# Deeper rotation of the softmax buffers in the attention tower, with the per-head staging blocks shared to make room

A Trainium2 kernel in raw Bass, reviewed for correctness before it was run.

## The reference

~~~python
import numpy as np
import jax
import jax.numpy as jnp
def _softmax(x, axis=-1):
    return jax.nn.softmax(x, axis=axis)
def _gelu(x):
    return jax.nn.gelu(x, approximate=True)
def _silu(x):
    return jax.nn.silu(x)
def _sigmoid(x):
    return jax.nn.sigmoid(x)
def _layernorm(x, axis=-1, eps=1e-05):
    m = jnp.mean(x, axis=axis, keepdims=True)
    v = jnp.var(x, axis=axis, keepdims=True)
    return (x - m) / jnp.sqrt(v + eps)
def _scatter_add(tgt, idx, src, axis=0):
    return tgt.at[idx].add(src)
def _segment_sum(src, seg, n):
    return jax.ops.segment_sum(src, seg, n)
kernel_name = 'mk_vit_tower_d1_tok_img4096_r4_0de3b4'
def setup_inputs(seed: int=0):
    np.random.seed(seed)
    _w = jnp.asarray
    def _rec_inputs():
        import jax
        import jax.numpy as jnp
        _rk = jax.random.key(seed)
        x = -0.00348982 + 0.707501 * jax.random.normal(jax.random.fold_in(_rk, 1), (64, 128, 64, 2), jnp.float32)
        return x
    x = _rec_inputs()
    def _L0_tok_setup():
        import jax, jax.numpy as jnp
        import numpy as np
        H, N, S, CH, LEN = (128, 64, 128, 1, 1024)
        def _s4d_kernel(log_dt, C, B, inv_A_real, A_imag, L):
            dt = jnp.exp(log_dt)
            Cc = C[..., 0] + 1j * C[..., 1]
            Bc = B[..., 0] + 1j * B[..., 1]
            A = -jnp.exp(inv_A_real) + 1j * A_imag
            rep = H // A.shape[0]
            A = jnp.tile(A, (rep, 1))
            Bc = jnp.tile(Bc, (rep, 1))
            dtA = A * dt[:, None]
            Cc = Bc[None, :, :] * Cc
            Cc = Cc * (jnp.exp(dtA) - 1.0) / A
            ell = jnp.arange(L, dtype=jnp.float32)
            V = jnp.exp(dtA[:, :, None] * ell)
            K = 2.0 * jnp.einsum('chn,hnl->chl', Cc, V).real
            return K.astype(jnp.float32)
        key = jax.random.key(seed)
        k1, k2 = jax.random.split(key, 2)
        log_dt = jax.random.uniform(k1, (H,), minval=float(np.log(0.001)), maxval=float(np.log(0.1))).astype(jnp.float32)
        inv_A_real = jnp.full((S, N), float(np.log(0.5)), dtype=jnp.float32)
        A_imag = jnp.tile((np.pi * jnp.arange(N, dtype=jnp.float32))[None, :], (S, 1))
        B = jnp.stack([jnp.ones((S, N), jnp.float32), jnp.zeros((S, N), jnp.float32)], axis=-1)
        C = (jax.random.normal(k2, (CH, H, N, 2)) * 0.5 ** 0.5).astype(jnp.float32)
        return {'log_dt': log_dt, 'C': C, 'B': B, 'inv_A_real': inv_A_real, 'A_imag': A_imag, 'L': LEN}
    _L0_tok_all = _L0_tok_setup()
    _L0_tok_in = {k: v for k, v in _L0_tok_all.items() if k in ('log_dt', 'B', 'inv_A_real', 'A_imag')}
    del _L0_tok_all
    def _L0_attn_setup():
        import jax, jax.numpy as jnp
        import numpy as np
        import math
        HIDDEN = 1024
        N_HEADS = 32
        N_KV_HEADS = 8
        HEAD_DIM = HIDDEN // N_HEADS
        GROUPS = N_HEADS // N_KV_HEADS
        ROPE_THETA = 10000.0
        TOKEN_BUDGET = 128
        INIT_BUDGET = 128
        RECENT_BUDGET = 128
        CHUNK = 16
        B, S = (1, 512)
        def _rotate_half(x):
            x1, x2 = jnp.split(x, 2, axis=-1)
            return jnp.concatenate([-x2, x1], axis=-1)
        def _rope(seq_len, dtype):
            inv_freq = 1.0 / ROPE_THETA ** (jnp.arange(0, HEAD_DIM, 2, dtype=jnp.float32) / HEAD_DIM)
            freqs = jnp.arange(seq_len, dtype=jnp.float32)[:, None] * inv_freq[None, :]
            emb = jnp.concatenate([freqs, freqs], axis=-1)
            return (jnp.cos(emb).astype(dtype), jnp.sin(emb).astype(dtype))
        key = jax.random.key(seed)
        ks = jax.random.split(key, 5)
        sc = 0.02
        return {'hidden_states': jax.random.normal(ks[0], (B, S, HIDDEN), dtype=jnp.float32), 'wq': jax.random.normal(ks[1], (N_HEADS * HEAD_DIM, HIDDEN), dtype=jnp.float32) * sc, 'wk': jax.random.normal(ks[2], (N_KV_HEADS * HEAD_DIM, HIDDEN), dtype=jnp.float32) * sc, 'wv': jax.random.normal(ks[3], (N_KV_HEADS * HEAD_DIM, HIDDEN), dtype=jnp.float32) * sc, 'wo': jax.random.normal(ks[4], (HIDDEN, N_HEADS * HEAD_DIM), dtype=jnp.float32) * sc}
    _L0_attn_all = _L0_attn_setup()
    _L0_attn_in = {k: v for k, v in _L0_attn_all.items() if k in ('wq', 'wk', 'wv', 'wo')}
    del _L0_attn_all
    def _L0_ffn_setup():
        import jax, jax.numpy as jnp
        import numpy as np
        SCALING = 16.0 / 8.0
        GAMMA = 1.0
        EPS = 1e-12
        key = jax.random.key(seed)
        ks = jax.random.split(key, 8)
        B, T, H, O = (4, 512, 1024, 1024)
        E_tot, E_act, r = (16, 4, 8)
        return {'x': jax.random.normal(ks[0], (B, T, H), jnp.float32), 'W_base': jax.random.normal(ks[1], (O, H), jnp.float32) * 0.02, 'b_base': jax.random.normal(ks[2], (O,), jnp.float32) * 0.02, 'lora_A': jax.random.normal(ks[3], (E_tot, r, H), jnp.float32) * 0.02, 'lora_B': jax.random.normal(ks[4], (E_tot, O, r), jnp.float32) * 0.02, 'router_W': jax.random.normal(ks[5], (E_tot, H), jnp.float32) * 0.02, 'router_b': jax.random.normal(ks[6], (E_tot,), jnp.float32) * 0.02, 'domain_prior': jax.random.uniform(ks[7], (E_tot,), jnp.float32), 'active': jnp.arange(E_act, dtype=jnp.int32)}
    _L0_ffn_all = _L0_ffn_setup()
    _L0_ffn_in = {k: v for k, v in _L0_ffn_all.items() if k in ('W_base', 'b_base', 'lora_A', 'lora_B', 'router_W', 'router_b', 'domain_prior', 'active')}
    del _L0_ffn_all
    return {'x': x, 'L0_tok_log_dt': _L0_tok_in['log_dt'], 'L0_tok_B': _L0_tok_in['B'], 'L0_tok_inv_A_real': _L0_tok_in['inv_A_real'], 'L0_tok_A_imag': _L0_tok_in['A_imag'], 'L0_attn_wq': _L0_attn_in['wq'], 'L0_attn_wk': _L0_attn_in['wk'], 'L0_attn_wv': _L0_attn_in['wv'], 'L0_attn_wo': _L0_attn_in['wo'], 'L0_ffn_W_base': _L0_ffn_in['W_base'], 'L0_ffn_b_base': _L0_ffn_in['b_base'], 'L0_ffn_lora_A': _L0_ffn_in['lora_A'], 'L0_ffn_lora_B': _L0_ffn_in['lora_B'], 'L0_ffn_router_W': _L0_ffn_in['router_W'], 'L0_ffn_router_b': _L0_ffn_in['router_b'], 'L0_ffn_domain_prior': _L0_ffn_in['domain_prior'], 'L0_ffn_active': _L0_ffn_in['active']}
def reference(x, L0_tok_log_dt, L0_tok_B, L0_tok_inv_A_real, L0_tok_A_imag, L0_attn_wq, L0_attn_wk, L0_attn_wv, L0_attn_wo, L0_ffn_W_base, L0_ffn_b_base, L0_ffn_lora_A, L0_ffn_lora_B, L0_ffn_router_W, L0_ffn_router_b, L0_ffn_domain_prior, L0_ffn_active):
    import jax
    import jax.numpy as jnp
    def _L0_tok_ref(log_dt, C, B, inv_A_real, A_imag, L):
        import jax, jax.numpy as jnp
        import numpy as np
        H, N, S, CH, LEN = (128, 64, 128, 1, 1024)
        def _s4d_kernel(log_dt, C, B, inv_A_real, A_imag, L):
            dt = jnp.exp(log_dt)
            Cc = C[..., 0] + 1j * C[..., 1]
            Bc = B[..., 0] + 1j * B[..., 1]
            A = -jnp.exp(inv_A_real) + 1j * A_imag
            rep = H // A.shape[0]
            A = jnp.tile(A, (rep, 1))
            Bc = jnp.tile(Bc, (rep, 1))
            dtA = A * dt[:, None]
            Cc = Bc[None, :, :] * Cc
            Cc = Cc * (jnp.exp(dtA) - 1.0) / A
            ell = jnp.arange(L, dtype=jnp.float32)
            V = jnp.exp(dtA[:, :, None] * ell)
            K = 2.0 * jnp.einsum('chn,hnl->chl', Cc, V).real
            return K.astype(jnp.float32)
        return _s4d_kernel(log_dt, C, B, inv_A_real, A_imag, L)
    def _L0_attn_ref(hidden_states, wq, wk, wv, wo):
        import jax, jax.numpy as jnp
        import numpy as np
        import math
        HIDDEN = 1024
        N_HEADS = 32
        N_KV_HEADS = 8
        HEAD_DIM = HIDDEN // N_HEADS
        GROUPS = N_HEADS // N_KV_HEADS
        ROPE_THETA = 10000.0
        TOKEN_BUDGET = 128
        INIT_BUDGET = 128
        RECENT_BUDGET = 128
        CHUNK = 16
        B, S = (1, 512)
        def _rotate_half(x):
            x1, x2 = jnp.split(x, 2, axis=-1)
            return jnp.concatenate([-x2, x1], axis=-1)
        def _rope(seq_len, dtype):
            inv_freq = 1.0 / ROPE_THETA ** (jnp.arange(0, HEAD_DIM, 2, dtype=jnp.float32) / HEAD_DIM)
            freqs = jnp.arange(seq_len, dtype=jnp.float32)[:, None] * inv_freq[None, :]
            emb = jnp.concatenate([freqs, freqs], axis=-1)
            return (jnp.cos(emb).astype(dtype), jnp.sin(emb).astype(dtype))
        b, s, _ = hidden_states.shape
        dtype = hidden_states.dtype
        NEG = jnp.finfo(dtype).min
        q = (hidden_states @ wq.T).reshape(b, s, N_HEADS, HEAD_DIM).transpose(0, 2, 1, 3)
        k = (hidden_states @ wk.T).reshape(b, s, N_KV_HEADS, HEAD_DIM).transpose(0, 2, 1, 3)
        v = (hidden_states @ wv.T).reshape(b, s, N_KV_HEADS, HEAD_DIM).transpose(0, 2, 1, 3)
        cos, sin = _rope(s, dtype)
        q = q * cos[None, None] + _rotate_half(q) * sin[None, None]
        k = k * cos[None, None] + _rotate_half(k) * sin[None, None]
        k = jnp.repeat(k, GROUPS, axis=1)
        v = jnp.repeat(v, GROUPS, axis=1)
        scores = jnp.einsum('bhqd,bhkd->bhqk', q, k) / math.sqrt(HEAD_DIM)
        q_pos = jnp.arange(s)[:, None]
        k_pos = jnp.arange(s)[None, :]
        causal = k_pos <= q_pos
        masked = jnp.where(causal[None, None], scores, NEG)
        pad = -s % CHUNK
        padded = jnp.pad(masked, ((0, 0), (0, 0), (0, 0), (0, pad)), constant_values=NEG)
        n_chunks = (s + pad) // CHUNK
        chunk_max = padded.reshape(b, N_HEADS, s, n_chunks, CHUNK).max(axis=-1)
        k_top = min(max(3, TOKEN_BUDGET // CHUNK), n_chunks)
        _, topk_idx = jax.lax.top_k(chunk_max, k_top)
        chunk_mask = jnp.any(topk_idx[..., None] == jnp.arange(n_chunks), axis=-2)
        tok_mask = jnp.repeat(chunk_mask, CHUNK, axis=-1)[..., :s]
        init_mask = k_pos < INIT_BUDGET
        recent_mask = k_pos > q_pos - RECENT_BUDGET
        allowed = causal[None, None] & (tok_mask | init_mask[None, None] | recent_mask[None, None])
        final = jnp.where(allowed, scores, NEG)
        attn = jax.nn.softmax(final, axis=-1)
        out = jnp.einsum('bhqk,bhkd->bhqd', attn, v)
        out = out.transpose(0, 2, 1, 3).reshape(b, s, N_HEADS * HEAD_DIM)
        return out @ wo.T
    def _L0_ffn_ref(x, W_base, b_base, lora_A, lora_B, router_W, router_b, domain_prior, active):
        import jax, jax.numpy as jnp
        import numpy as np
        SCALING = 16.0 / 8.0
        GAMMA = 1.0
        EPS = 1e-12
        y = jnp.einsum('bth,oh->bto', x, W_base) + b_base
        A = lora_A[active]
        Bm = lora_B[active]
        z = jnp.einsum('bth,erh->bter', x, A)
        contribs = jnp.einsum('bter,eor->bteo', z, Bm) * SCALING
        logits = jnp.einsum('bth,eh->bte', x, router_W) + router_b
        logits = logits[..., active]
        prior = domain_prior[active]
        alpha = jax.nn.softmax(jnp.log(prior + EPS) + logits / GAMMA, axis=-1)
        return y + jnp.einsum('bteo,bte->bto', contribs, alpha)
    h = _L0_tok_ref(L0_tok_log_dt, x, L0_tok_B, L0_tok_inv_A_real, L0_tok_A_imag, 1024)
    h = h + _L0_attn_ref(_layernorm(h, axis=-1), L0_attn_wq, L0_attn_wk, L0_attn_wv, L0_attn_wo)
    h = h + _L0_ffn_ref(_layernorm(h, axis=-1), L0_ffn_W_base, L0_ffn_b_base, L0_ffn_lora_A, L0_ffn_lora_B, L0_ffn_router_W, L0_ffn_router_b, L0_ffn_domain_prior, L0_ffn_active)
    return h
_drawn_inputs = setup_inputs
def setup_inputs(seed=0):
    import zlib
    import numpy as np
    out = dict(_drawn_inputs(seed))
    spreads = {'L0_tok_inv_A_real': (-0.6931471824645996, 0.2)}
    factors = {'L0_ffn_router_b': 64.0, 'L0_ffn_domain_prior': 8.001}
    for name, (base, spread) in spreads.items():
        noise = np.random.default_rng([zlib.crc32(name.encode()), seed]).standard_normal(out[name].shape)
        drawn = base * np.exp(spread * noise) if base else spread * noise
        out[name] = jnp.asarray(drawn.astype(out[name].dtype))
    for name, factor in factors.items():
        out[name] = (out[name] * factor).astype(out[name].dtype)
    return out
~~~

## The kernel before

This version passed the check below.

Parts that the change does not touch are left out, as marked.

~~~python
import math
from contextlib import ExitStack
import concourse.bass as bass
import numpy as np
from concourse import mybir
P = 128
ALU = mybir.AluOpType
ACT = mybir.ActivationFunctionType
AX_X = mybir.AxisListType.X
F32 = mybir.dt.float32
F16 = mybir.dt.float16
I32 = mybir.dt.int32
CB, T, NS, D = 64, 128, 64, 1024
L0 = 256
L1 = D // L0
CH = 8
NCH = T // CH
HQ, HKV, HD = 32, 8, 32
GR = HQ // HKV
KC = D // P
NQKV = (HQ + 2 * HKV) * HD
NQ, NO = NQKV // P, D // P
NE, NA, R = 16, 4, 8
AR = NA * R + NA
ROUND = 12582912.0
TURN = 6.2831850
XS = 512.0
LSHIFT = 2.0 ** -20
EPS = 1e-5
NEG = -3e38
SCALING = 2.0
C_ID, C_Q, C_L0, C_MASK, C_COS, C_SIN, C_E = 0, 128, 129, 385, 513, 545, 577
C_KEEP = T + 2 * HD
C_DR = C_E + 1
C_OWN = C_DR + R
C_ONE = C_OWN + 1
C_ALL = C_ONE + 1
# ... lines 38 to 53 left out
def token_kernel(nc, sem, x, log_dt, b_re_im, inv_a, a_imag, const, ident, w, tok_h):
    with ExitStack() as ctx:
        def sb(name, shape, dt=F32):
            return ctx.enter_context(nc.sbuf_tensor(name, shape, dt))
        def pb(name, shape, dt=F32):
            return ctx.enter_context(nc.psum_tensor(name, shape, dt))
# ... lines 60 to 76 left out
        NT = 2 * L1 + 2
# ... lines 78 to 93 left out
        kout = ctx.enter_context(nc.sbuf_tensor("kout", [P, 2, 4, 2, L0], F32, side="right"))
# ... lines 95 to 139 left out
        def _(sp):
# ... lines 141 to 153 left out
            for name in ("wq", "wk", "wv"):
                n = w[name].shape[0] // P
                sp.dma_start(w["raw_a"][:, at:at + n], w[name].rearrange("(i p) k -> p i k", p=P)).then_inc(w["qkv_in"], 16)
                at += n
            def load_wo(h):
                to = h // 16 * 512 + h % GR * P + h // GR % 4 * HD
                sp.dma_start(w["raw_b"][:, :, to:to + HD],
                             w["wo"].rearrange("(i p) k -> p i k", p=P)[:, :, h * HD:(h + 1) * HD]).then_inc(w["wo_in"], 16)
            def store(c):
                for g in range(CH // 4):
# ... lines 164 to 180 left out
        def _(pool):
# ... lines 182 to 189 left out
            def body(ch, r):
# ... lines 191 to 194 left out
                else:
                    pool.wait_ge(s_z12, ch + 1)
                    pool.wait_ge(s_v, ch + 1)
                    nc.gpsimd.tensor_tensor(z[:, r], z[:, r], z2[:, r], ALU.add).then_inc(s_z, 1)
                if exists(ch + 3):
                    swap(ch + 3, 1 - r)
# ... lines 201 to 205 left out
        def _(act):
# ... lines 207 to 220 left out
            for i in range(2):
                nc.scalar.activation(tab[:, i * half:(i + 1) * half, :],
                                     tps[i][:, :, :, :].rearrange("p r a b -> p (r a b)")[:, 0:half * P]
                                     .rearrange("p (a b) -> p a b", b=P), ACT.Copy).then_inc(s_tev, 1)
            def copies(c, h0, h1):
                for h in range(h0, h1):
                    act.wait_ge(s_kp, c * CH + h + 1)
                    if h % 4 == 0 and (not isinstance(c, int) or c >= 1):
                        act.wait_ge(s_kst[h // 4 % 2], c * 32)
                    nc.scalar.activation(kout[:, h // 4 % 2, h % 4], kps[h % 4][:, :, :], ACT.Copy).then_inc(s_kev, 1)
            def body(ch, r):
                def decay(nxt):
# ... lines 233 to 239 left out
                def sine(nxt):
                    act.wait_ge(s_f, ch + 2)
                    nc.scalar.activation(u[:, nxt], u[:, nxt], ACT.Sin, bias=qb[:, 0:1], scale=TURN).then_inc(s_sin, 1)
                if exists(ch - 1):
                    copies(ch - 1, 0, CH if r else 4)
# ... lines 245 to 253 left out
        def _(dve):
# ... lines 255 to 259 left out
            V = nc.vector
            TS, TT, STT = V.tensor_scalar, V.tensor_tensor, V.scalar_tensor_tensor
# ... lines 262 to 270 left out
            step(TS(tab_c[:, 0, NT - 1], turns[:, 0], 1.0, None, ALU.mult))
            TS(whole[:, :, :], turns[:, :, :], ROUND, -ROUND, ALU.add, ALU.add).then_inc(s_whole, 1)
            dve.wait_ge(s_whole, 1)
            step(TT(turns[:, :, :], turns[:, :, :], whole[:, :, :], ALU.subtract))
# ... lines 275 to 394 left out
S_QKV, S_O, S_B, S_AR, S_LB, U_SC, U_O, U_B, U_AR, U_L, P_QKV, P_O, P_B, P_AR, P_LB, N_SCALES = range(16)
def prepare_weights(nc, sem, w, keep):
    with ExitStack() as ctx:
        def sb(name, shape, dt=F32):
            return ctx.enter_context(nc.sbuf_tensor(name, shape, dt))
        def pb(name, shape, dt=F32):
            return ctx.enter_context(nc.psum_tensor(name, shape, dt))
# ... lines 402 to 444 left out
        TENSOR = {"qkv": 0, "o": 1, "b": 2}
        J_HOT, J_AR, J_LB, J_PICK, J_END = 14, 16, 2 * NQ, 2 * NQ + 6, 2 * NQ + 2 * NO
        block = ctx.enter_context(nc.Block())
        @block.sync
        def _(sp):
# ... lines 450 to 452 left out
            sp.dma_start(rw[:, :], w["router_w"]).then_inc(s_small, 16)
            sp.dma_start(acti[:, :], w["active"].rearrange("(o a) -> o a", o=1).to_broadcast([P, NA])).then_inc(s_small, 16)
            sp.dma_start(prb[:, 0:1], w["prior"].rearrange("(e o) -> e o", o=1)).then_inc(s_small, 16)
            sp.dma_start(prb[:, 1:2], w["router_b"].rearrange("(e o) -> e o", o=1)).then_inc(s_small, 16)
            sp.dma_start(keep["bias"][:, :], w["b_base"].rearrange("(o n) -> o n", o=1).to_broadcast([P, D])).then_inc(s_small, 16)
            for c in range(KC):
                sp.dma_start(lb[:, c], w["lora_b"][:, c * P:(c + 1) * P, :].rearrange("e o r -> o e r")).then_inc(s_in[3], 16)
# ... lines 460 to 474 left out
        def _(act):
            nc.scalar.activation(id16[:, :], const[:, C_ID:C_ID + P], ACT.Copy).then_inc(s_cst, 1)
            def high(j):
                raw, i, a, name = jobs[j]
# ... lines 479 to 481 left out
                nc.scalar.activation(keep[name + "_hi"][:, 4 * a:4 * a + 4, i * P:(i + 1) * P], ring[j % 4][:, :, :],
                                     ACT.Copy, scale=scal[:, S_QKV + TENSOR[name]:S_QKV + TENSOR[name] + 1]).then_inc(s_whi, 1)
            for j in range(J_LB):
                high(j)
            act.wait_ge(s_lbt, 1)
            nc.scalar.activation(lbt[:, :], ps_b[:, :, :].rearrange("p a b -> p (a b)"), ACT.Copy).then_inc(s_lbt, 1)
            for j in range(J_LB, J_END):
                high(j)
# ... lines 490 to 493 left out
            nc.scalar.activation(keep["lbs"][:, :], ps_b[:, :, :].rearrange("p a b -> p (a b)"), ACT.Copy,
                                 scale=scal[:, S_LB:S_LB + 1]).then_inc(s_lbt, 1)
            nc.scalar.activation(keep["ar_hi"][:, :, :], ps_ar[:, :, :], ACT.Copy,
                                 scale=scal[:, S_AR:S_AR + 1]).then_inc(s_lbt, 1)
            for j in range(J_END, len(jobs)):
                high(j)
        @block.vector
        def _(dve):
            V = nc.vector
            TS, TT, STT = V.tensor_scalar, V.tensor_tensor, V.scalar_tensor_tensor
# ... lines 504 to 509 left out
            def hot_step(ins):
                k[0] += 1
                ins.then_inc(s_hot, 1)
                dve.wait_ge(s_hot, k[0])
            def absmax(col, src):
                V.tensor_reduce(mx[:, col:col + 1], src, mybir.AxisListType.XY, ALU.max,
                                apply_absolute_value=True).then_inc(s_lmx, 1)
            def powers(c0, c1):
# ... lines 518 to 520 left out
                scale_step(TS(s.bitcast(I32), p.bitcast(I32), -1.0, float((127 + 14 + 127) << 23), ALU.mult, ALU.add))
            def col(i):
                return scal[:, i:i + 1]
            def low(j):
# ... lines 525 to 527 left out
                STT(keep[name + "_lo"][cut], ring[j % 4][:, :, :], col(S_QKV + TENSOR[name]), keep[name + "_hi"][cut],
                    ALU.mult, ALU.subtract).then_inc(s_wlo, 1)
            dve.wait_ge(s_all, 1)
            powers(0, 1)
            scale_step(TT(col(U_SC), col(P_QKV), col(P_QKV), ALU.mult))
            TS(col(U_SC), col(U_SC), -1.0 / math.sqrt(HD) / 64.0, None, ALU.mult).then_inc(s_scal[0], 1)
            for j in range(J_HOT):
                low(j)
# ... lines 536 to 550 left out
            powers(1, 2)
            STT(col(U_O), col(P_QKV), 2.0 ** -17, col(P_O), ALU.mult, ALU.mult).then_inc(s_scal[1], 1)
            dve.wait_ge(s_ps, 1)
            TS(prs[:, :], ps_p[:, 0], 1e-12, None, ALU.add).then_inc(s_pr, 1)
            for j in range(2 * NQ, J_LB + 2):
                low(j)
# ... lines 557 to 566 left out
            powers(2, 3)
            TS(col(U_B), col(P_B), 2.0 ** -14 / XS, None, ALU.mult).then_inc(s_scal[2], 1)
            powers(3, 5)
            scale_step(TS(col(U_AR), col(P_AR), 2.0 ** -14 / XS, None, ALU.mult))
            STT(col(U_L), col(P_AR), SCALING * 2.0 ** -17, col(P_LB), ALU.mult, ALU.mult).then_inc(s_scal[3], 1)
            dve.wait_ge(s_pr, 2)
            TT(keep["lp"][:, :], prs[:, :], ps_p[:, 1], ALU.add)
# ... lines 574 to 618 left out
def tower(nc, sem, tok_h, keep, out):
    with ExitStack() as ctx:
        def sb(name, shape, dt=F32):
            return ctx.enter_context(nc.sbuf_tensor(name, shape, dt))
        def pb(name, shape, dt=F32):
            return ctx.enter_context(nc.psum_tensor(name, shape, dt))
        table, id16, scal, minus_half = (keep[k] for k in ("table", "id16", "scal", "minus_half"))
        mask = table[:, 0:T]
        hin = sb("hin", [P, D])
        stats1 = sb("stats1", [P, 2, 6])
        mv1 = sb("mv1", [P, 2])
        var1 = sb("var1", [P, 1])
        rstd1 = sb("rstd1", [P, 1])
        xyn = sb("xyn", [P, D])
        xy_hl = sb("xy_hl", [P, 2, D], F16)
        xt = sb("xt", [P, 2, KC, P], F16)
        rope_a = sb("rope_a", [P, 16, HD])
        rope_b = sb("rope_b", [P, 16, HD])
        heads = sb("heads", [P, 5, 8, P], F16)
        stack = sb("stack", [P, 4, 8, P], F16)
        kstack = sb("kstack", [P, 2, HKV, P], F16)
        v_hi = sb("v_hi", [P, 2, HKV * HD], F16)
        v_lo = sb("v_lo", [P, 2, HKV * HD], F16)
        marks = sb("marks", [P, 4])
        probs = sb("probs", [P, 2, GR, T])
        negmax = sb("negmax", [P, 2, GR])
        sums = sb("sums", [P, 2, GR])
        rsum = sb("rsum", [P, 2, GR])
        share = sb("share", [P, 2, GR])
        p_hl = sb("p_hl", [P, 2, 2, GR, T], F16)
        probs_t = sb("probs_t", [P, 8, 2, GR, T], F16)
        at_hi = sb("at_hi", [P, 2, GR, T], F16)
        at_lo = sb("at_lo", [P, 2, GR, T], F16)
        r = sb("r", [P, 2, D])
        stats2 = sb("stats2", [P, 2, 6])
        mv2 = sb("mv2", [P, 2])
        var2 = sb("var2", [P, 1])
        rstd2 = sb("rstd2", [P, 1])
        yt = sb("yt", [P, 2, KC, P], F16)
        logit = sb("logit", [P, NA])
        lmax = sb("lmax", [P, 1])
        lexp = sb("lexp", [P, NA])
        lsum = sb("lsum", [P, 1])
        lrec = sb("lrec", [P, 1])
        alpha = sb("alpha", [P, NA])
        za = sb("za", [P, NA * R])
        zs = sb("zs", [P, 2, 2, NA * R], F16)
        zt = sb("zt", [P, P], F16)
        score = [pb(f"score{i}", [P, GR, T]) for i in range(2)]
        pv = pb("pv", [P, GR, T])
        bank_a = [pb(f"bank_a{i}", [P, 512]) for i in range(2)]
        bank_b = [pb(f"bank_b{i}", [P, 512]) for i in range(2)]
# ... lines 671 to 708 left out
        s_lev = sem("lora_added")
        s_norm = sem("probs_normalised")
        s_plo = sem("probs_low")
        s_rope2 = sem("rope_added")
        s_rstd1 = sem("rstd1")
        s_rstd2 = sem("rstd2")
        s_xlo = sem("xn_low")
        s_ylo = sem("yn_low")
        s_bias = sem("bias_added")
        s_hin = sem("h_loaded")
        s_res = sem("residual_loaded")
        s_out = sem("out_stored")
        s_pt = [sem(f"probs_turned{i}") for i in range(2)]
        s_st = {c: sem(f"heads_turned_{c}") for c in ("k", 0, 1, 2, 3)}
        s_xt = sem("xn_turned")
        s_yt = sem("yn_turned")
        MADE = {"k": 1, 0: 2, 1: 3, 2: 4, 3: 5}
        def at(turn, b):
            turn(b, b % 2, 0 <= b < CB, -1 <= b < CB - 1, -2 <= b < CB - 2, 1 <= b <= CB, 2 <= b <= CB + 1)
        def turns(eng, turn):
            for b in range(-2, 4):
                at(turn, b)
            with eng.Fori(2, CB // 2 - 2) as pair:
                turn(pair * 2, 0, True, True, True, True, True)
                turn(pair * 2 + 1, 1, True, True, True, True, True)
            for b in range(CB - 4, CB + 2):
                at(turn, b)
        def some(n):
            return not isinstance(n, int) or n > 0
        def await_(eng, s, n):
            if some(n):
                eng.wait_ge(s, n)
        def normed(b):
            return min(b + 2, CB) if isinstance(b, int) else b + 2
        block = ctx.enter_context(nc.Block())
        @block.sync
        def _(sp):
            def load_h(i):
                sp.dma_start(hin[:, :], tok_h[bass.ds(i, 1)].rearrange("o t k -> (o t) k")).then_inc(s_hin, 16)
            load_h(0)
            def turn(b, par, attention, qkv, norm, rest, finish):
                n, m, p, f = b + 1, b + 2, b - 1, b - 2
                def turn_probs(c, u):
                    sp.wait_ge(s_plo, c * 8 + (u + 1))
                    await_(sp, s_pv, c * 2 - (1 - u // 4))
                    sp.dma_start_transpose(probs_t[:, u].rearrange("p a g t -> p (a g) t"),
                                           p_hl[:, u % 2].rearrange("p a g t -> p (a g t)")).then_inc(s_pt[u % 2], 16)
                def turn_heads(c):
                    sp.wait_ge(s_hlo, n * 5 + MADE[c])
                    src = heads[:, 4 if c == "k" else c].rearrange("p h t -> p (h t)")
                    if c == "k":
                        await_(sp, s_score, b * 8)
                        dst = kstack[:, 1 - par]
                    else:
                        if attention:
                            sp.wait_ge(s_score, b * 8 + (2 * c + 2))
                        dst = stack[:, c]
                    sp.dma_start_transpose(dst, src).then_inc(s_st[c], 16)
                if rest and (not isinstance(b, int) or b <= CB):
                    turn_probs(p, 7)
                if rest:
                    await_(sp, s_out, (p - 1) * 16)
                    sp.dma_start(r[:, 1 - par], tok_h[bass.ds(p, 1)].rearrange("o t k -> (o t) k")).then_inc(s_res, 16)
                if attention:
                    turn_probs(b, 0)
                if finish:
                    sp.wait_ge(s_ylo, f + 1)
                    await_(sp, s_ff, f * 2)
                    sp.dma_start_transpose(yt[:, :, :, :].rearrange("p a c t -> p (a c) t"),
                                           xy_hl[:, :, :].rearrange("p a k -> p (a k)")).then_inc(s_yt, 16)
# ... lines 779 to 784 left out
                if qkv:
                    turn_heads(0)
                    turn_heads(1)
                if norm and (not isinstance(b, int) or m + 1 < CB):
                    sp.wait_ge(s_xn, m + 1)
                    load_h(m + 1)
                if attention:
                    turn_probs(b, 3)
                if norm:
                    sp.wait_ge(s_xlo, m + 1)
                    await_(sp, s_q, n * 2 + 2 if qkv else 0)
                    sp.dma_start_transpose(xt[:, :, :, :].rearrange("p a c t -> p (a c) t"),
                                           xy_hl[:, :, :].rearrange("p a k -> p (a k)")).then_inc(s_xt, 16)
# ... lines 798 to 804 left out
                if qkv:
                    turn_heads(3)
                if finish:
                    sp.wait_ge(s_lev, f * 2 + 2)
                    sp.dma_start(out[bass.ds(f, 1)].rearrange("o t k -> (o t) k"), r[:, par]).then_inc(s_out, 16)
            for b in range(-2, CB + 2):
                at(turn, b)
            sp.wait_ge(s_out, CB * 16)
        @block.gpsimd
        def _(pool):
            TT = nc.gpsimd.tensor_tensor
            def turn(b, par, attention, qkv, norm, rest, finish):
                n, m, p, f = b + 1, b + 2, b - 1, b - 2
                def normalise(u):
                    pool.wait_ge(s_rec, b * 8 + (u + 1))
                    x = probs[:, u % 2]
                    TT(x, x, rsum[:, u % 2].unsqueeze(2).to_broadcast([P, GR, T]), ALU.mult).then_inc(s_norm, 1)
                def probs_low(c, u):
                    pool.wait_ge(s_phi, c * 8 + (u + 1))
                    TT(p_hl[:, u % 2, 1], probs[:, u % 2], p_hl[:, u % 2, 0], ALU.subtract).then_inc(s_plo, 1)
                def rope(j):
                    hs = 8 if j == 0 else 16
                    pool.wait_ge(s_rope, n * 3 + (j + 1))
                    TT(rope_a[:, 0:hs], rope_a[:, 0:hs], rope_b[:, 0:hs], ALU.add).then_inc(s_rope2, 1)
                def low(s_hi, count, done):
                    pool.wait_ge(s_hi, count)
                    TT(xy_hl[:, 1], xyn[:, :], xy_hl[:, 0], ALU.subtract).then_inc(done, 1)
                if rest:
                    probs_low(p, 7)
                if finish:
                    pool.wait_ge(s_bn2, f * 4 + 4)
                    TT(rstd2[:, :], var2[:, :], minus_half[:, :], ALU.pow).then_inc(s_rstd2, 1)
                if attention:
                    normalise(0)
                    probs_low(b, 0)
# ... lines 840 to 846 left out
                if finish:
                    pool.wait_ge(s_yn, f + 1)
                    TT(r[:, par], r[:, par], keep["bias"][:, :], ALU.add).then_inc(s_bias, 1)
                if attention:
                    normalise(2)
# ... lines 852 to 867 left out
                if attention:
                    probs_low(b, 4)
                    normalise(5)
                    probs_low(b, 5)
                    normalise(6)
                    probs_low(b, 6)
                    normalise(7)
            turns(pool, turn)
        @block.scalar
        def _(act):
            A = nc.scalar.activation
            def turn(b, par, attention, qkv, norm, rest, finish):
                n, m, p, f = b + 1, b + 2, b - 1, b - 2
                def exps(u):
                    act.wait_ge(s_max, b * 8 + (u + 1))
                    if u >= 2 or some(b):
                        act.wait_ge(s_rec, b * 8 + (u - 1))
                    for g in range(GR):
                        ins = A(probs[:, u % 2, g], probs[:, u % 2, g], ACT.Exp, bias=negmax[:, u % 2, g:g + 1],
                                scale=-1.0, accum_out=sums[:, u % 2, g:g + 1])
                    ins.then_inc(s_exp, 1)
                def probs_high(c, u):
                    act.wait_ge(s_norm, c * 8 + (u + 1))
                    if u >= 2 or some(c):
                        act.wait_ge(s_pt[u % 2], c * 64 + u // 2 * 16)
                    A(p_hl[:, u % 2, 0], probs[:, u % 2], ACT.Copy).then_inc(s_phi, 1)
                def attention_high(a):
                    act.wait_ge(s_pv, p * 2 + (a + 1))
                    await_(act, s_w, p * 2)
                    A(at_hi[:, a], pv[:, :, :], ACT.Copy, scale=2.0 ** -14).then_inc(s_ahi, 1)
                def heads_high(c):
                    job = 0 if c == "k" else c // 2 + 1
                    act.wait_ge(s_rope2, n * 3 + (job + 1))
                    await_(act, s_st[c], n * 16)
                    if c == "k":
                        src = rope_a[:, 0:8].unsqueeze(2).to_broadcast([P, 8, 2, HD])
                        dst = heads[:, 4].rearrange("p h (s w d) -> p h s w d", s=2, w=2)[:, :, :, 0]
                    else:
                        src = rope_a[:, c % 2 * 8:c % 2 * 8 + 8].unsqueeze(2).to_broadcast([P, 8, 2, HD])
                        dst = heads[:, c, :, 0:2 * HD].rearrange("p h (s d) -> p h s d", s=2)
                    A(dst, src, ACT.Copy).then_inc(s_hhi, 1)
                if rest:
                    probs_high(p, 7)
                if attention:
                    exps(0)
                if rest:
                    attention_high(0)
                if attention:
                    probs_high(b, 0)
                if finish:
                    act.wait_ge(s_yn, f + 1)
                    act.wait_ge(s_xt, normed(b) * 16)
                    A(xy_hl[:, 0], xyn[:, :], ACT.Copy).then_inc(s_yhi, 1)
                if attention:
                    exps(1)
# ... lines 923 to 926 left out
                if qkv:
                    act.wait_ge(s_kv, n + 1)
                    if rest and some(p):
                        act.wait_ge(s_pv, p * 2 + 2)
                    A(v_hi[:, 1 - par], bank_a[1][:, HKV * HD:2 * HKV * HD], ACT.Copy, scale=LSHIFT).then_inc(s_vhi, 1)
                if attention:
                    probs_high(b, 1)
# ... lines 934 to 942 left out
                if norm:
                    act.wait_ge(s_xn, m + 1)
                    if finish:
                        act.wait_ge(s_yt, f * 16 + 16)
                    A(xy_hl[:, 0], xyn[:, :], ACT.Copy).then_inc(s_xhi, 1)
                if finish:
                    act.wait_ge(s_lmax, f + 1)
                    A(lexp[:, :], logit[:, :], ACT.Exp, bias=lmax[:, 0:1], scale=1.0, accum_out=lsum[:, 0:1]).then_inc(s_lexp, 1)
                if attention:
                    probs_high(b, 3)
# ... lines 953 to 955 left out
                if finish:
                    act.wait_ge(s_zt, f + 1)
                    await_(act, s_lo, f * 2)
                    A(zt[:, :], router[:, 0:P // 2].bitcast(F16), ACT.Copy).then_inc(s_zev, 1)
                if attention:
                    probs_high(b, 4)
# ... lines 962 to 965 left out
                    probs_high(b, 5)
                    exps(6)
                    probs_high(b, 6)
                    exps(7)
            turns(act, turn)
        @block.vector
        def _(dve):
            V = nc.vector
            TS, TT, STT = V.tensor_scalar, V.tensor_tensor, V.scalar_tensor_tensor
            def col(i):
                return scal[:, i:i + 1]
            def turn(b, par, attention, qkv, norm, rest, finish):
                n, m, p, f = b + 1, b + 2, b - 1, b - 2
                def maxima(u):
                    dve.wait_ge(s_score, b * 8 + (u + 1))
                    if u >= 2 or some(b):
                        dve.wait_ge(s_plo, b * 8 + (u - 1))
                    V.memset(marks[:, u % 2:u % 2 + 1], 0.0)
                    for g in range(GR):
                        ins = V.tensor_tensor_reduce(probs[:, u % 2, g], score[u % 2][:, g], mask,
                                                     col(U_SC), 3e38, ALU.add, ALU.min, negmax[:, u % 2, g:g + 1])
                    ins.then_inc(s_max, 1)
                def invert(u):
                    dve.wait_ge(s_exp, b * 8 + (u + 1))
                    if u >= 2 or some(b):
                        dve.wait_ge(s_norm, b * 8 + (u - 1))
                    TS(share[:, u % 2], sums[:, u % 2], 2.0 ** -14, None, ALU.mult).then_inc(s_share, 1)
                    dve.wait_ge(s_share, b * 8 + (u + 1))
                    V.reciprocal(rsum[:, u % 2], share[:, u % 2]).then_inc(s_rec, 1)
                def attention_low(a):
                    dve.wait_ge(s_ahi, p * 2 + (a + 1))
                    await_(dve, s_w, p * 2)
                    STT(at_lo[:, a], pv[:, :, :], 2.0 ** -14, at_hi[:, a], ALU.mult, ALU.subtract).then_inc(s_alo, 1)
                def rope(j):
                    if j == 0:
                        dve.wait_ge(s_kv, n + 1)
                        src, hs = bank_a[1][:, 0:HKV * HD], 8
                    else:
                        dve.wait_ge(s_q, n * 2 + j)
                        src, hs = (bank_a[0], bank_c)[j - 1][:, :], 16
                    done = n * 5 + (0, 1, 3)[j]
                    if some(done):
                        dve.wait_ge(s_hhi, done)
                        dve.wait_ge(s_hlo, done)
                    src = src.rearrange("p (h d) -> p h d", d=HD)
                    half = HD // 2
                    cos = table[:, T:T + HD].unsqueeze(1).to_broadcast([P, hs, HD])
                    TT(rope_a[:, 0:hs], src, cos, ALU.mult)
                    for lo, hi in ((0, half), (half, 0)):
                        sin = table[:, T + HD + lo:T + HD + lo + half].unsqueeze(1).to_broadcast([P, hs, half])
                        ins = TT(rope_b[:, 0:hs, lo:lo + half], src[:, :, hi:hi + half], sin, ALU.mult)
                    ins.then_inc(s_rope, 1)
                def v_low():
                    dve.wait_ge(s_vhi, n + 1)
                    STT(v_lo[:, 1 - par], bank_a[1][:, HKV * HD:2 * HKV * HD], LSHIFT, v_hi[:, 1 - par],
                        ALU.mult, ALU.subtract).then_inc(s_vlo, 1)
                def heads_low(c):
                    dve.wait_ge(s_hhi, n * 5 + MADE[c])
                    if c == "k":
                        at, full_ = 4, rope_a[:, 0:8]
                        dst = heads[:, 4].rearrange("p h (s w d) -> p h s w d", s=2, w=2)[:, :, :, 1]
                    else:
                        at, full_ = c, rope_a[:, c % 2 * 8:c % 2 * 8 + 8]
                        dst = heads[:, c, :, 2 * HD:4 * HD].rearrange("p h (s d) -> p h s d", s=2)
                    hi = heads[:, at, :, 0:HD].unsqueeze(2).to_broadcast([P, 8, 2, HD])
                    TT(dst, full_.unsqueeze(2).to_broadcast([P, 8, 2, HD]), hi, ALU.subtract).then_inc(s_hlo, 1)
                def half_stats(src, i, stats, s_bn):
                    V.bn_stats(stats[:, i], src[:, i * 512:(i + 1) * 512]).then_inc(s_bn, 1)
                def spread(stats, mv, var, mark, s_bn, c):
                    dve.wait_ge(s_bn, c * 4 + 2)
                    V.memset(mark, 0.0)
                    V.bn_aggr(mv[:, :], stats[:, :, :].rearrange("p a b -> p (a b)")).then_inc(s_bn, 1)
                    dve.wait_ge(s_bn, c * 4 + 3)
                    TS(var[:, :], mv[:, 1:2], EPS, 1.0 / (XS * XS), ALU.add, ALU.mult).then_inc(s_bn, 1)
                def add_wo(c, half_, i):
                    dve.wait_ge(s_w, c * 2 + (i + 1))
                    if i == 0:
                        dve.wait_ge(s_res, c * 16 + 16)
                    cut = slice(i * 512, (i + 1) * 512)
                    STT(r[:, half_, cut], bank_b[1 - i][:, :], col(U_O), r[:, half_, cut], ALU.mult, ALU.add).then_inc(s_wev, 1)
                    dve.wait_ge(s_wev, c * 2 + (i + 1))
                def add_ffn(i):
                    dve.wait_ge(s_ff, f * 2 + (i + 1))
                    dve.wait_ge(s_bias, f + 1)
                    cut = slice(i * 512, (i + 1) * 512)
                    STT(r[:, par, cut], bank_b[1 - i][:, :], col(U_B), r[:, par, cut], ALU.mult, ALU.add).then_inc(s_fev, 1)
                def add_lora(i):
                    dve.wait_ge(s_lo, f * 2 + (i + 1))
                    dve.wait_ge(s_fev, f * 2 + (i + 1))
                    cut = slice(i * 512, (i + 1) * 512)
                    STT(r[:, par, cut], low_rank[i], col(U_L), r[:, par, cut], ALU.mult, ALU.add).then_inc(s_lev, 1)
                if attention:
                    maxima(0)
# ... lines 1059 to 1066 left out
                if finish:
                    dve.wait_ge(s_rstd2, f + 1)
                    dve.wait_ge(s_xlo, normed(b))
                    TS(xyn[:, :], r[:, par], mv2[:, 0:1], rstd2[:, 0:1], ALU.subtract, ALU.mult).then_inc(s_yn, 1)
                if attention:
                    maxima(1)
# ... lines 1073 to 1099 left out
                if norm:
                    dve.wait_ge(s_rstd1, m + 1)
                    if finish:
                        dve.wait_ge(s_ylo, f + 1)
                    TS(xyn[:, :], hin[:, :], mv1[:, 0:1], rstd1[:, 0:1], ALU.subtract, ALU.mult).then_inc(s_xn, 1)
                if finish:
                    dve.wait_ge(s_ar, f + 1)
                    STT(logit[:, :], router[:, NA * R:AR], col(U_AR), keep["lp"][:, :], ALU.mult, ALU.add).then_inc(s_zd, 1)
                    dve.wait_ge(s_zd, f * 4 + 1)
                    V.tensor_reduce(lmax[:, :], logit[:, :], AX_X, ALU.max, negate=True).then_inc(s_lmax, 1)
                if attention:
                    maxima(4)
                if finish:
                    dve.wait_ge(s_lexp, f + 1)
                    V.reciprocal(lrec[:, :], lsum[:, :]).then_inc(s_zd, 1)
                    dve.wait_ge(s_zd, f * 4 + 2)
                    TS(alpha[:, :], lexp[:, :], lrec[:, 0:1], LSHIFT, ALU.mult, ALU.mult).then_inc(s_zd, 1)
                    dve.wait_ge(s_zd, f * 4 + 3)
                    TT(za[:, :].rearrange("p (a r) -> p a r", r=R), router[:, 0:NA * R].rearrange("p (a r) -> p a r", r=R),
                       alpha[:, :].unsqueeze(2).to_broadcast([P, NA, R]), ALU.mult).then_inc(s_z, 1)
                    dve.wait_ge(s_z, f + 1)
                    await_(dve, s_zt, f)
                    zb = za[:, :].unsqueeze(1).to_broadcast([P, 2, NA * R])
                    V.tensor_copy(zs[:, 0], zb).then_inc(s_zd, 1)
                    dve.wait_ge(s_zd, f * 4 + 4)
                    TT(zs[:, 1], zb, zs[:, 0], ALU.subtract).then_inc(s_zs, 1)
                if qkv:
                    rope(2)
# ... lines 1128 to 1154 left out
        def _(pe):
            MM = nc.tensor.matmul
            def turn(b, par, attention, qkv, norm, rest, finish):
                n, m, p, f = b + 1, b + 2, b - 1, b - 2
                def scores(u):
                    if u % 2 == 0:
                        pe.wait_ge(s_st[u // 2], b * 16 + 16)
                    if u == 0:
                        pe.wait_ge(s_st["k"], b * 16 + 16)
                    if u >= 2 or some(b):
                        pe.wait_ge(s_max, b * 8 + (u - 1))
# ... lines 1166 to 1203 left out
                def q(j, part):
                    if part == 0 and j == 0:
                        await_(pe, s_rope, n * 3 - 1)
                    elif part == 0:
                        await_(pe, s_rope, n * 3)
                        if finish:
                            await_(pe, s_lev, f * 2)
                    dense((bank_a[0], bank_c)[j][:, :], xs, "qkv", slice(j * 512, (j + 1) * 512), part, s_q)
                def wo(j, part):
# ... lines 1213 to 1222 left out
                def lora(j):
                    if j == 0:
                        pe.wait_ge(s_zev, f + 1)
                    else:
                        pe.wait_ge(s_rope, n * 3 + 3 if qkv else CB * 3)
                    MM(low_rank[j], zt[:, :], keep["lbs"][:, j * 512:(j + 1) * 512],
                       start=True, stop=True).then_inc(s_lo, 1)
# ... lines 1230 to 1252 left out
                if finish:
                    pe.wait_ge(s_yt, f * 16 + 16)
                    if rest:
                        pe.wait_ge(s_ahi, p * 2 + 2)
                        pe.wait_ge(s_alo, p * 2 + 2)
                    await_(pe, s_lev, f * 2)
                    for part in range(2):
                        dense(router[:, 0:AR], ys, "ar", slice(0, AR), part, s_ar)
# ... lines 1261 to 1288 left out
def vit_tower_kernel(nc, x, log_dt, b_re_im, inv_a, a_imag, wq, wk, wv, wo, wb, b_base, lora_a, lora_b,
                     router_w, router_b, prior, active, const_in, out):
    tok_h = nc.dram_tensor("tok_h", [CB, T, D], F32).ap()
    with ExitStack() as ctx:
        def sem(name):
            return ctx.enter_context(nc.semaphore(name))
        def sb(name, shape, dt=F32):
            return ctx.enter_context(nc.sbuf_tensor(name, shape, dt))
        table = sb("table", [P, C_KEEP])
        raw_scope = ctx.enter_context(ExitStack())
        const = raw_scope.enter_context(nc.sbuf_tensor("const", [P, C_ALL], F32, side="right"))
        raw_a = raw_scope.enter_context(nc.sbuf_tensor("raw_a", [P, NQ, D], F32, side="right"))
        raw_b = raw_scope.enter_context(nc.sbuf_tensor("raw_b", [P, NO, D], F32, side="right"))
# ... lines 1302 to 1318 left out
_INS = ['x', 'L0_tok_log_dt', 'L0_tok_B', 'L0_tok_inv_A_real', 'L0_tok_A_imag', 'L0_attn_wq', 'L0_attn_wk', 'L0_attn_wv',
        'L0_attn_wo', 'L0_ffn_W_base', 'L0_ffn_b_base', 'L0_ffn_lora_A', 'L0_ffn_lora_B', 'L0_ffn_router_W',
        'L0_ffn_router_b', 'L0_ffn_domain_prior', 'L0_ffn_active']
def kernel(**inputs):
# ... lines 1323 to 1328 left out
    for name in _INS:
        a = _np.ascontiguousarray(inputs[name])
        arrays[f"in_{name}_dram"] = a
        args.append(nc.dram_tensor(f"in_{name}_dram", a.shape, _mybir.dt.from_np(a.dtype), kind="ExternalInput").ap())
    arrays["constants_dram"] = constants()
    args.append(nc.dram_tensor("constants_dram", (P, C_ALL), F32, kind="ExternalInput").ap())
    args.append(nc.dram_tensor("out_0_dram", (CB, T, D), F32, kind="ExternalOutput").ap())
# ... lines 1336 to 1339 left out
~~~

## The change

The softmax chain of a head group runs through three engines: maxima on VectorE, exponentials on ScalarE, normalising on GpSimd and the fp16 split on ScalarE and GpSimd. The change gives `probs`, `negmax`, `sums`, `rsum` and `share` four rotating slots instead of two. The SBUF for this comes from `heads`, which shrinks from five blocks to three: query groups 0 and 2 share block 0, groups 1 and 3 share block 1, and the keys keep block 2. The waits that guard reuse are moved to match both rotations.

~~~diff
--- before.py
+++ after.py
@@ -633,19 +633,19 @@
         xy_hl = sb("xy_hl", [P, 2, D], F16)
         xt = sb("xt", [P, 2, KC, P], F16)
         rope_a = sb("rope_a", [P, 16, HD])
         rope_b = sb("rope_b", [P, 16, HD])
-        heads = sb("heads", [P, 5, 8, P], F16)
+        heads = sb("heads", [P, 3, 8, P], F16)
         stack = sb("stack", [P, 4, 8, P], F16)
         kstack = sb("kstack", [P, 2, HKV, P], F16)
         v_hi = sb("v_hi", [P, 2, HKV * HD], F16)
         v_lo = sb("v_lo", [P, 2, HKV * HD], F16)
         marks = sb("marks", [P, 4])
-        probs = sb("probs", [P, 2, GR, T])
-        negmax = sb("negmax", [P, 2, GR])
-        sums = sb("sums", [P, 2, GR])
-        rsum = sb("rsum", [P, 2, GR])
-        share = sb("share", [P, 2, GR])
+        probs = sb("probs", [P, 4, GR, T])
+        negmax = sb("negmax", [P, 4, GR])
+        sums = sb("sums", [P, 4, GR])
+        rsum = sb("rsum", [P, 4, GR])
+        share = sb("share", [P, 4, GR])
         p_hl = sb("p_hl", [P, 2, 2, GR, T], F16)
         probs_t = sb("probs_t", [P, 8, 2, GR, T], F16)
         at_hi = sb("at_hi", [P, 2, GR, T], F16)
         at_lo = sb("at_lo", [P, 2, GR, T], F16)
@@ -722,8 +722,9 @@
         s_st = {c: sem(f"heads_turned_{c}") for c in ("k", 0, 1, 2, 3)}
         s_xt = sem("xn_turned")
         s_yt = sem("yn_turned")
         MADE = {"k": 1, 0: 2, 1: 3, 2: 4, 3: 5}
+        BLOCK = {"k": 2, 0: 0, 1: 1, 2: 0, 3: 1}
         def at(turn, b):
             turn(b, b % 2, 0 <= b < CB, -1 <= b < CB - 1, -2 <= b < CB - 2, 1 <= b <= CB, 2 <= b <= CB + 1)
         def turns(eng, turn):
             for b in range(-2, 4):
@@ -754,9 +755,9 @@
                     sp.dma_start_transpose(probs_t[:, u].rearrange("p a g t -> p (a g) t"),
                                            p_hl[:, u % 2].rearrange("p a g t -> p (a g t)")).then_inc(s_pt[u % 2], 16)
                 def turn_heads(c):
                     sp.wait_ge(s_hlo, n * 5 + MADE[c])
-                    src = heads[:, 4 if c == "k" else c].rearrange("p h t -> p (h t)")
+                    src = heads[:, BLOCK[c]].rearrange("p h t -> p (h t)")
                     if c == "k":
                         await_(sp, s_score, b * 8)
                         dst = kstack[:, 1 - par]
                     else:
@@ -816,13 +817,13 @@
             def turn(b, par, attention, qkv, norm, rest, finish):
                 n, m, p, f = b + 1, b + 2, b - 1, b - 2
                 def normalise(u):
                     pool.wait_ge(s_rec, b * 8 + (u + 1))
-                    x = probs[:, u % 2]
-                    TT(x, x, rsum[:, u % 2].unsqueeze(2).to_broadcast([P, GR, T]), ALU.mult).then_inc(s_norm, 1)
+                    x = probs[:, u % 4]
+                    TT(x, x, rsum[:, u % 4].unsqueeze(2).to_broadcast([P, GR, T]), ALU.mult).then_inc(s_norm, 1)
                 def probs_low(c, u):
                     pool.wait_ge(s_phi, c * 8 + (u + 1))
-                    TT(p_hl[:, u % 2, 1], probs[:, u % 2], p_hl[:, u % 2, 0], ALU.subtract).then_inc(s_plo, 1)
+                    TT(p_hl[:, u % 2, 1], probs[:, u % 4], p_hl[:, u % 2, 0], ALU.subtract).then_inc(s_plo, 1)
                 def rope(j):
                     hs = 8 if j == 0 else 16
                     pool.wait_ge(s_rope, n * 3 + (j + 1))
                     TT(rope_a[:, 0:hs], rope_a[:, 0:hs], rope_b[:, 0:hs], ALU.add).then_inc(s_rope2, 1)
@@ -879,33 +880,34 @@
             def turn(b, par, attention, qkv, norm, rest, finish):
                 n, m, p, f = b + 1, b + 2, b - 1, b - 2
                 def exps(u):
                     act.wait_ge(s_max, b * 8 + (u + 1))
-                    if u >= 2 or some(b):
-                        act.wait_ge(s_rec, b * 8 + (u - 1))
+                    if u >= 4 or some(b):
+                        act.wait_ge(s_rec, b * 8 + (u - 3))
                     for g in range(GR):
-                        ins = A(probs[:, u % 2, g], probs[:, u % 2, g], ACT.Exp, bias=negmax[:, u % 2, g:g + 1],
-                                scale=-1.0, accum_out=sums[:, u % 2, g:g + 1])
+                        ins = A(probs[:, u % 4, g], probs[:, u % 4, g], ACT.Exp, bias=negmax[:, u % 4, g:g + 1],
+                                scale=-1.0, accum_out=sums[:, u % 4, g:g + 1])
                     ins.then_inc(s_exp, 1)
                 def probs_high(c, u):
                     act.wait_ge(s_norm, c * 8 + (u + 1))
                     if u >= 2 or some(c):
                         act.wait_ge(s_pt[u % 2], c * 64 + u // 2 * 16)
-                    A(p_hl[:, u % 2, 0], probs[:, u % 2], ACT.Copy).then_inc(s_phi, 1)
+                    A(p_hl[:, u % 2, 0], probs[:, u % 4], ACT.Copy).then_inc(s_phi, 1)
                 def attention_high(a):
                     act.wait_ge(s_pv, p * 2 + (a + 1))
                     await_(act, s_w, p * 2)
                     A(at_hi[:, a], pv[:, :, :], ACT.Copy, scale=2.0 ** -14).then_inc(s_ahi, 1)
                 def heads_high(c):
                     job = 0 if c == "k" else c // 2 + 1
                     act.wait_ge(s_rope2, n * 3 + (job + 1))
-                    await_(act, s_st[c], n * 16)
+                    before, count = {"k": ("k", n), 0: (2, n), 1: (3, n), 2: (0, n + 1), 3: (1, n + 1)}[c]
+                    await_(act, s_st[before], count * 16)
                     if c == "k":
                         src = rope_a[:, 0:8].unsqueeze(2).to_broadcast([P, 8, 2, HD])
-                        dst = heads[:, 4].rearrange("p h (s w d) -> p h s w d", s=2, w=2)[:, :, :, 0]
+                        dst = heads[:, 2].rearrange("p h (s w d) -> p h s w d", s=2, w=2)[:, :, :, 0]
                     else:
                         src = rope_a[:, c % 2 * 8:c % 2 * 8 + 8].unsqueeze(2).to_broadcast([P, 8, 2, HD])
-                        dst = heads[:, c, :, 0:2 * HD].rearrange("p h (s d) -> p h s d", s=2)
+                        dst = heads[:, BLOCK[c], :, 0:2 * HD].rearrange("p h (s d) -> p h s d", s=2)
                     A(dst, src, ACT.Copy).then_inc(s_hhi, 1)
                 if rest:
                     probs_high(p, 7)
                 if attention:
@@ -977,22 +979,22 @@
             def turn(b, par, attention, qkv, norm, rest, finish):
                 n, m, p, f = b + 1, b + 2, b - 1, b - 2
                 def maxima(u):
                     dve.wait_ge(s_score, b * 8 + (u + 1))
-                    if u >= 2 or some(b):
-                        dve.wait_ge(s_plo, b * 8 + (u - 1))
+                    if u >= 4 or some(b):
+                        dve.wait_ge(s_plo, b * 8 + (u - 3))
                     V.memset(marks[:, u % 2:u % 2 + 1], 0.0)
                     for g in range(GR):
-                        ins = V.tensor_tensor_reduce(probs[:, u % 2, g], score[u % 2][:, g], mask,
-                                                     col(U_SC), 3e38, ALU.add, ALU.min, negmax[:, u % 2, g:g + 1])
+                        ins = V.tensor_tensor_reduce(probs[:, u % 4, g], score[u % 2][:, g], mask,
+                                                     col(U_SC), 3e38, ALU.add, ALU.min, negmax[:, u % 4, g:g + 1])
                     ins.then_inc(s_max, 1)
                 def invert(u):
                     dve.wait_ge(s_exp, b * 8 + (u + 1))
-                    if u >= 2 or some(b):
-                        dve.wait_ge(s_norm, b * 8 + (u - 1))
-                    TS(share[:, u % 2], sums[:, u % 2], 2.0 ** -14, None, ALU.mult).then_inc(s_share, 1)
+                    if u >= 4 or some(b):
+                        dve.wait_ge(s_norm, b * 8 + (u - 3))
+                    TS(share[:, u % 4], sums[:, u % 4], 2.0 ** -14, None, ALU.mult).then_inc(s_share, 1)
                     dve.wait_ge(s_share, b * 8 + (u + 1))
-                    V.reciprocal(rsum[:, u % 2], share[:, u % 2]).then_inc(s_rec, 1)
+                    V.reciprocal(rsum[:, u % 4], share[:, u % 4]).then_inc(s_rec, 1)
                 def attention_low(a):
                     dve.wait_ge(s_ahi, p * 2 + (a + 1))
                     await_(dve, s_w, p * 2)
                     STT(at_lo[:, a], pv[:, :, :], 2.0 ** -14, at_hi[:, a], ALU.mult, ALU.subtract).then_inc(s_alo, 1)
@@ -1021,13 +1023,13 @@
                         ALU.mult, ALU.subtract).then_inc(s_vlo, 1)
                 def heads_low(c):
                     dve.wait_ge(s_hhi, n * 5 + MADE[c])
                     if c == "k":
-                        at, full_ = 4, rope_a[:, 0:8]
-                        dst = heads[:, 4].rearrange("p h (s w d) -> p h s w d", s=2, w=2)[:, :, :, 1]
+                        at, full_ = 2, rope_a[:, 0:8]
+                        dst = heads[:, 2].rearrange("p h (s w d) -> p h s w d", s=2, w=2)[:, :, :, 1]
                     else:
-                        at, full_ = c, rope_a[:, c % 2 * 8:c % 2 * 8 + 8]
-                        dst = heads[:, c, :, 2 * HD:4 * HD].rearrange("p h (s d) -> p h s d", s=2)
+                        at, full_ = BLOCK[c], rope_a[:, c % 2 * 8:c % 2 * 8 + 8]
+                        dst = heads[:, BLOCK[c], :, 2 * HD:4 * HD].rearrange("p h (s d) -> p h s d", s=2)
                     hi = heads[:, at, :, 0:HD].unsqueeze(2).to_broadcast([P, 8, 2, HD])
                     TT(dst, full_.unsqueeze(2).to_broadcast([P, 8, 2, HD]), hi, ALU.subtract).then_inc(s_hlo, 1)
                 def half_stats(src, i, stats, s_bn):
                     V.bn_stats(stats[:, i], src[:, i * 512:(i + 1) * 512]).then_inc(s_bn, 1)
~~~

## The check

The check is the build for the chip, then a run in the instruction-level simulator with its race detector on. The run must end, and the outputs must be finite and agree with the reference within bounds. The ways it can end:

A. it passes
B. a data race: two accesses to the same memory (SBUF, PSUM or DRAM) that nothing orders, a PSUM bank conflict among them
C. a semaphore race: a wait that different increments can meet, or an increment or clear that is not ordered with a wait and can change what the wait sees
D. deadlock or hang: instructions wait on each other for ever, whether the build finds the cycle, the simulator stops, or the run times out
E. NaN or inf turns up in an output or on the way
F. wrong values: finite, but they differ from the reference by more than the check allows
G. a read of memory that was never written or still holds another tile's data, or an access out of bounds
H. the build refuses the kernel: no space, an operand or instruction that the hardware rules do not allow, or a check of the builder such as low-precision accumulation
I. the chip stops the program with an error

## The review, before the run

**Shared `heads` blocks (most risk).** `heads_high` is the first writer of a block, and the last reader is the transpose in `turn_heads`.
- For c=2 it waits on `s_st[0]` at (n+1)*16, so this trip's transpose of group 0 has landed. c=3 does the same with `s_st[1]`.
- For c=0 and c=1 it waits on `s_st[2]` and `s_st[3]` at n*16, so the previous trip's second tenant has left. At n=0 the count is 0 and the wait is rightly skipped.
- `heads_low` follows `s_hhi`, and the SP transpose follows `s_hlo`, so the VectorE accesses to the old tenant are ordered too.
- The key block keeps its own count. All index sites agree on `BLOCK` or 2.

**Deadlock from the new waits.** ScalarE now stalls at `heads_high(2)` until SP has issued `turn_heads(0)` in the same trip.
- SP must first pass the transposes of groups 0 to 2 and the `yt` transpose. It then needs `s_hlo` n*5+2 and `s_score` b*8+2.
- `heads_high(2)` already needs `rope(2)` on VectorE. That stands after `maxima(4)` (`s_score` b*8+5) and waits for `s_hlo` n*5+3.
- `rope(2)` also follows the `s_lexp` wait, so `heads_high(2)` must stand after the `lexp` activation and hence after `probs_high(b, 2)`.
- On Pool, the old wait of `maxima(4)` for `s_plo` b*8+3 shows that `probs_low(b, 2)` precedes the Pool half of `rope(2)`. Otherwise the passing version would have hung.
- `turn_heads(1)` needs `s_score` b*8+4 and `s_hlo` n*5+3, which `rope(2)` also implies.
- `heads_high(0)` and `heads_high(1)` need SP work of the previous trip only. The prologue trip b=-1 has no score wait.
- No cycle is found. Every other changed wait is weaker, which cannot create one.

**`probs` and its statistics.** The unit number is b*8+u, and 8 is a multiple of 4, so slots continue across trips.
- `maxima(u)` waits for `s_plo` at b*8+(u-3), exactly unit u-4. For u=3 that is b*8, covering `probs_low(p, 7)` in slot 3.
- `exps(u)` waits for `s_rec` of u-4 before rewriting `sums`.
- `invert(u)` waits for `s_norm` of u-4 before rewriting `share` and `rsum`.
- `negmax` is safe because `s_plo` of u-4 follows its exponentials.
- The skip for u<4 at b=0 is right. The looped region starts at b=4, so b*8-3 is positive.

**Buffers that stay at two.**
- `p_hl` is guarded by `s_pt[u % 2]`.
- `score[u % 2]` and `marks[:, u % 2]` are ordered by PE waiting for `s_max` b*8+(u-1), which does not use the relaxed waits.

**Orderings that the old waits gave for free.**
- `rope_a`, `rope_b`, `v_hi`, `v_lo`, `at_hi`, `at_lo`, `xyn`, `xy_hl`, `r` and `zs` each have direct waits in the shown code (`s_hhi`/`s_hlo`, `s_pv`, `s_w`, `s_xlo`/`s_ylo`, `s_xt`/`s_yt`, `s_bias`, `s_zt`).
- None leans on `s_plo` of u-2.

**Semaphore counts.** Each `s_st[c]` has one transfer in flight. For c=0, `heads_high(2)` waits out transfer n before `heads_high(0)` of n+1 can enable the next. For c=2, `heads_high(0)` does the same. PE's wait at b*16+16 precedes the next transfer through `s_score`.

**Space.** `heads` frees 4096 bytes per partition, `probs` takes 4096, and the four small tensors add 128 in total. The tower then needs about 87 KB, and the kept weights and table about 123 KB. That is near 210.6 KB of about 212.8 KB (the Trainium skill's page "SBUF — State Buffer" gives about 208 KiB as usable), so it is tight but fits. Offsets move by multiples of 32 bytes, so the transposes keep their alignment.

**Contents and numerics.** Every new slot is written in full before it is read. The arithmetic is unchanged.

**Least trust:** the same-trip waits in `heads_high(2)` and `heads_high(3)`, since their exact places on ScalarE are not shown.

A 87, B 4, C 1, D 4, E 0, F 1, G 1, H 2, I 0.
Forecast: A.

## The result

The version passed the check. It also gave the right result on a Trainium2 chip.

## Which parts matter

Each of these was run through the same check:

- the change without its part at lines 758 to 824 (from `src = heads[:, 4 if c == "k" else c].rearrange("p h t -> p (h t)")`) of the kernel before: was refused by the build ("IndexError: index 4 for dimension 1 is out of range [0, 3) for [128, 3, 8, 128]. Note bass does not support negative indexing. /   line 812, in _: at(turn, b) /   line 728, in at: turn(b, b % 2, 0 <= b < CB, -1 <= b < CB - 1, -2 <= b < CB - 2, 1 <= b <= CB, 2 <= b <= CB + 1)")
- the change without its part at lines 883 to 893 (from `if u >= 2 or some(b):`) of the kernel before: read memory that it had not written, or went out of bounds ("RuntimeError: Attempt to read data for sbuf tensor sums (id: 82) accessed memory that's potentially conflicting with /   - raw_a (line 1302, ")
- the change without its part at lines 990 to 1029 (from `if u >= 2 or some(b):`) of the kernel before: was refused by the build ("IndexError: index 4 for dimension 1 is out of range [0, 3) for [128, 3, 8, 128]. Note bass does not support negative indexing. /   line 731, in turns: at(turn, b) /   line 728, in at: turn(b, b % 2, 0 <= b < CB, -1 <= b < CB - 1, -2 <= b < CB - 2, 1 <= b <= CB, 2 <= b <= CB + 1)")

## Why

**The shared staging blocks.** Block 0 serves query groups 0 and 2, and each tenant waits for the other's DMA transpose.
- In one trip, `heads_high(0)` fills the high parts and `heads_low(0)` the low parts, which brings `s_hlo` to n*5+2. `turn_heads(0)` waits for that count, and its completion brings `s_st[0]` to (n+1)*16.
- `heads_high(2)` waits for exactly that count, from `2: (0, n + 1)` in `before, count = {...}[c]`.
- Group 2's transpose then brings `s_st[2]` to (n+1)*16. The next trip, whose n is one larger, meets it through `0: (2, n)`.
- At n=0 that count is 0, and `await_` skips it. Block 1 works the same way with groups 1 and 3, and the key block keeps `"k": ("k", n)`.

Had each group kept its own old count, `heads_high(2)` would, of the transposes, have waited only for last trip's group 2. It could then overwrite group 0 during its transpose (not run).

**The new same-trip wait.** On SP, `turn_heads(0)` stands after `turn_probs(b, 0)` and the `yt` transpose. On VectorE, `rope(2)` stands after `maxima(4)`.
- `heads_high(2)` already needed `rope(2)`, through `s_rope2`. `maxima(4)` needs `s_score` at b*8+5, more than the b*8+2 and b*8+4 that `turn_heads(0)` and `turn_heads(1)` ask for.
- `rope(2)` itself waits for `s_hlo` at n*5+3, which covers their other wait.
- Some of SP's work ahead of `turn_heads(0)` is in lines left out; the simulated run ended, which a cycle there would have prevented.

**Four softmax slots.** Eight units per trip is a multiple of 4, so `u % 4` continues across trips.
- `maxima(u)` waits for `s_plo` at b*8+(u-3), the count after unit u-4, which is the slot's former tenant. `exps` does the same with `s_rec` and `invert` with `s_norm`.
- For b=1, u=0 the count is 5, and the fifth increment belongs to unit 4, which used slot 0.
- A count one lower would no longer by itself cover the slot's former tenant (not run; other waits and program order may still cover it).

**Buffers left at two.** `p_hl` is held by `s_pt[u % 2]`, and `score` by PE waiting for `s_max` at b*8+(u-1). Neither depended on the loosened waits.

**What the runs decide.**
- Without the part at 883 to 893, `exps` writes only slots 0 and 1 of `sums`, while `invert` reads `sums[:, u % 4]`. Unit 2 is the first where the two indices differ, so slot 2 is read unwritten. The tool named `sums`, and said its bytes may conflict with `raw_a`.
- Without the part at 758 to 824, `turn_heads` still indexes block 4 of 3. Without the part at 990 to 1029, `heads_low` does. Both were refused with "index 4 for dimension 1 is out of range".

**Not settled.** No run isolates the moved waits in `heads_high`, or the relaxed wait in `maxima`. The two refusals stopped at `heads`, so they say nothing of the `% 4` lines left out with it. No timing is shown, so any gain in speed is open.

## On a chip

The version gave the right result on a Trainium2 chip, so that question is closed for the run reported; the number of runs and the timing are not shown. The Trainium skill's page "DMA: Bandwidth & Descriptors" warns that transposes in flight on two descriptor streams can corrupt each other silently. Every transpose in the printed code is issued from the sync engine, so the change adds no second stream there.

## The review in hindsight

The forecast was right. Two steps decided it. One traced each block's former tenant through `s_st`, and the other showed that `heads_high(2)` already depended on `rope(2)`, which stands behind `maxima(4)`. The second turned lines that are left out into an ordering argument, by using the fact that the earlier version did not hang.

One step was thin. The review says "`heads_high(0)` and `heads_high(1)` need SP work of the previous trip only", then "Every other changed wait is weaker". The word "other" rightly leaves the first pair out, since both of its waits are stronger than before: `heads_high(0)` now waits for group 2's transpose and `heads_high(1)` for group 3's, both later on SP than the old targets. The waits behind those transposes were not counted: by `2 * c + 2`, `s_score` at b*8+6 and b*8+8, and `s_hlo` at n*5+4 and n*5+5. These come from score and head work of the previous trip, so the conclusion stands, but the sentence alone does not prove it.

The space total rests partly on allocations that are not printed. The safer figure is the net change, 4096 bytes freed against 4096 plus 128 taken, and the build accepted it.

## What to carry to other kernels

When a rotation is deepened, list every engine's index into each rotated tensor and change them together; here one engine left at two slots made another read a slot that was never written. Then check that each reuse wait names the unit exactly one rotation back, by putting in one real trip and unit number. When two users come to share a block, make each wait for the other's last reader at its full count, since the Trainium skill's page "DMA: Bandwidth & Descriptors" says only the full 16 means that the data has landed. Then place any new same-trip wait in the code order of every engine that its chain of waits passes through, and look for a cycle.
